# A change to a kernel

A Trainium2 kernel in Tile. Each change is traced through the code before it is run; then its result is given, and at the end why.

## The inputs

From the reference program:

~~~python
kernel_name = 'mk_hybrid_d1_jaxref_r8_71bbf6'
~~~

The reference program's inputs, by name, type and shape:

~~~text
L0_attn_a_in_features: float32 [8, 512, 128]
L0_attn_a_w_q: float32 [1024, 128]
L0_attn_a_w_k: float32 [1024, 128]
L0_attn_a_w_v: float32 [1024, 128]
L0_attn_a_w_o: float32 [128, 1024]
L0_attn_b_Wq: float32 [16, 128, 64]
L0_attn_b_Wk: float32 [16, 128, 64]
L0_attn_b_Wv: float32 [16, 128, 64]
L0_attn_b_Wo: float32 [1024, 128]
L0_attn_b_gamma: float32 [128]
L0_attn_b_beta: float32 [128]
L0_ffn_Win: float32 [128, 64]
L0_ffn_bin_: float32 [64]
L0_ffn_W1: float32 [64, 16]
L0_ffn_b1: float32 [64, 16]
L0_ffn_W2: float32 [64, 16]
L0_ffn_b2: float32 [64]
L0_ffn_Wout: float32 [64, 128]
L0_ffn_bout: float32 [128]
~~~

## The kernel

This version passes the check below.

~~~python
from contextlib import ExitStack
import concourse.bass as bass
import concourse.tile as tile
from concourse import act_sets
from concourse import mybir
from concourse.masks import make_identity
from concourse._compat import with_exitstack
FP = mybir.dt.float32
HP = mybir.dt.float16
BF = mybir.dt.bfloat16
AF = mybir.ActivationFunctionType
ALU = mybir.AluOpType
AX = mybir.AxisListType
PSUM = bass.MemoryType.PSUM
NEG = -1.0e30
BIG = 3.0e38
ACT_SET = [t.name for t in act_sets.SETS].index("natural_log_exp_and_others")
TCOPTS = dict(schedule_with_timeline_sim=True)
WS = 64.0
SIDE_PER = 1
A_WAIT = 8
W_LN = 3
W_Y = 2
W_T = 2
T_POST = 20
T_PREB = 20
T_PREA = 36
T_PREV = 40
W_V = 3
W_P = 4
QKB = 4
G1_HEAD = 6
G1_RATE = 2
T_PREB0 = 34
LEAD = 20
HI = "p"
LAG = 2
MS = 16.0
@with_exitstack
def block_kernel(
    ctx: ExitStack,
    tc: tile.TileContext,
    x: bass.AP,
    a_wq: bass.AP,
    a_wk: bass.AP,
    a_wv: bass.AP,
    a_wo: bass.AP,
    b_wq: bass.AP,
    b_wk: bass.AP,
    b_wv: bass.AP,
    b_wo: bass.AP,
    gamma: bass.AP,
    beta: bass.AP,
    f_win: bass.AP,
    f_bin: bass.AP,
    f_w1: bass.AP,
    f_b1: bass.AP,
    f_w2: bass.AP,
    f_b2: bass.AP,
    f_wout: bass.AP,
    f_bout: bass.AP,
    out: bass.AP,
):
    nc = tc.nc
    B, S, D = x.shape
    H, _, E = b_wq.shape
    NCH = S // 128
    NP = H // 2
    INNER = f_w1.shape[1]
    M = f_win.shape[1]
    HK = INNER // 2
    NB = NCH * (NCH + 1) // 2
    OFF = [128 * (i * (i + 1) // 2) for i in range(NCH)]
    TOT = NB * 128
    const = ctx.enter_context(tc.tile_pool(name="const", bufs=1))
    psS = ctx.enter_context(tc.tile_pool(name="psS", bufs=3, space=PSUM))
    psM = ctx.enter_context(tc.tile_pool(name="psM", bufs=2, space=PSUM))
    psO = ctx.enter_context(tc.tile_pool(name="psO", bufs=1, space=PSUM))
    psF = ctx.enter_context(tc.tile_pool(name="psF", bufs=1, space=PSUM))
    psY = ctx.enter_context(tc.tile_pool(name="psY", bufs=1, space=PSUM))
    xpool = ctx.enter_context(tc.tile_pool(name="x", bufs=1))
    xs = {}
    def load(b):
        xs[b] = xpool.tile([128, NCH, D], FP, name=f"x{b}", tag=f"x_{b % 3}")
        nc.sync.dma_start(out=xs[b], in_=x[b].rearrange("(c p) d -> p c d", p=128))
    load(0)
    nc.scalar.add_instruction(
        mybir.InstLoadActFuncSet(
            name=nc.get_next_instruction_name(), act_func_set_id=ACT_SET, ins=[], outs=[]
        )
    )
    ident = const.tile([128, 128], FP, name="ident")
    make_identity(nc, ident)
    maskf = const.tile([128, 128], FP, name="maskf")
    nc.gpsimd.memset(maskf, 0.0)
    nc.gpsimd.affine_select(
        maskf, maskf, pattern=[[-1, 128]], compare_op=ALU.is_ge, fill=NEG, base=0,
        channel_multiplier=1,
    )
    mask = const.tile([128, S], BF, name="mask")
    nc.vector.memset(mask[:, : S - 128], 0.0)
    nc.vector.tensor_copy(mask[:, S - 128 :], maskf)
    MH = const.tile([128, D], HP, name="MH")
    ML = const.tile([128, D], HP, name="ML")
    GH = const.tile([128, D], HP, name="GH")
    GL = const.tile([128, D], HP, name="GL")
    wq = [const.tile([128, H * E], HP, name=f"wq{i}") for i in range(2)]
    wk = [const.tile([128, H * E], HP, name=f"wk{i}") for i in range(2)]
    wv = [const.tile([128, H * E], HP, name=f"wv{i}") for i in range(2)]
    wo = const.tile([128, NP, D], FP, name="wo")
    win2 = const.tile([128, 2, M], FP, name="win2")
    w1p = const.tile([128, HK], FP, name="w1p")
    b1p = const.tile([128, HK], FP, name="b1p")
    w2p = const.tile([128, HK], FP, name="w2p")
    b2p = const.tile([128, 1], FP, name="b2p")
    binp = const.tile([128, 1], FP, name="binp")
    wout2 = const.tile([128, D], FP, name="wout2")
    bout3 = const.tile([3, NCH, D], HP, name="bout3")
    ones3 = const.tile([3, 128], HP, name="ones3")
    nc.vector.memset(ones3, 1.0)
    gammab = const.tile([128, D], FP, name="gammab")
    betab = const.tile([128, D], FP, name="betab")
    sm = ctx.enter_context(tc.tile_pool(name="sm", bufs=4))
    yp = ctx.enter_context(tc.tile_pool(name="yp", bufs=2))
    ytp = ctx.enter_context(tc.tile_pool(name="ytp", bufs=2))
    qkp = ctx.enter_context(tc.tile_pool(name="qk", bufs=2))
    ppool = ctx.enter_context(tc.tile_pool(name="pp", bufs=3))
    fp_ = ctx.enter_context(tc.tile_pool(name="ffn", bufs=2))
    def flat(t):
        return t.rearrange("p a b -> p (a b)")
    def wait(n):
        for _ in range(n):
            yield
    def ln_stats(src, eps):
        st = sm.tile([128, NCH, 6], FP, name="st")
        mv = sm.tile([128, NCH, 2], FP, name="mv", bufs=6)
        rs = sm.tile([128, NCH], FP, name="rs", bufs=6)
        ve = sm.tile([128, NCH], FP, name="ve")
        nw = sm.tile([128, NCH], FP, name="nw")
        for c in range(NCH):
            nc.vector.bn_stats(st[:, c, :], src[:, c, :])
        for c in range(NCH):
            nc.vector.bn_aggr(mv[:, c, :], st[:, c, :])
        nc.vector.tensor_scalar(ve, mv[:, :, 1], eps, None, ALU.add)
        nc.scalar.activation(rs, ve, AF.Ln)
        nc.scalar.activation(rs, rs, AF.Exp, scale=-0.5)
        yield from wait(W_LN)
        nc.vector.tensor_tensor(nw, rs, rs, ALU.mult)
        nc.vector.tensor_tensor(nw, nw, ve, ALU.mult)
        nc.vector.tensor_scalar(nw, nw, -0.5, 1.5, ALU.mult, ALU.add)
        nc.vector.tensor_tensor(rs, rs, nw, ALU.mult)
        return mv, rs
    def layernorm(src, dst, eps):
        mv, rs = yield from ln_stats(src, eps)
        for c in range(NCH):
            nc.vector.tensor_scalar(
                dst[:, c, :], src[:, c, :], mv[:, c, 0:1], rs[:, c : c + 1], ALU.subtract, ALU.mult
            )
        yield from wait(W_Y)
    def transposed(y):
        p = psM.tile([128, 512], FP, name="yT", tag="psM")
        for c in range(NCH):
            nc.tensor.transpose(p[:, c * 128 : c * 128 + 128], y[:, c, :], ident)
        return p
    def split(dst_hi, dst_lo, p):
        nc.scalar.copy(dst_hi, p)
        nc.vector.tensor_tensor(dst_lo, p, dst_hi, ALU.subtract)
    def softmax(scores, scale, den):
        pt = ppool.tile([128, TOT], FP, name="P")
        nmx = sm.tile([128, NCH], FP, name="nmx")
        for i in reversed(range(NCH)):
            w = 128 * (i + 1)
            ps = psS.tile([128, 512], FP, name="ps", tag="psS")
            scores(ps, i, w)
            seg = pt[:, OFF[i] : OFF[i] + w]
            nc.vector.tensor_tensor_reduce(
                out=seg, in0=ps[:, :w], in1=mask[:, S - w :], scale=-scale, scalar=BIG,
                op0=ALU.add, op1=ALU.min, accum_out=nmx[:, i : i + 1],
            )
            nc.scalar.activation(
                seg, seg, AF.Exp, bias=nmx[:, i : i + 1], scale=-1.0,
                accum_out=None if den is None else den[:, i : i + 1],
            )
            yield
        phl = phlp.tile([128, 2, TOT], HP, name="phl")
        k = cnt[0] % len(HI)
        cnt[0] += 1
        if HI[k] == "a":
            nc.scalar.copy(phl[:, 0, :], pt)
        elif HI[k] == "v":
            nc.vector.tensor_copy(phl[:, 0, :], pt)
        else:
            nc.gpsimd.tensor_scalar(phl[:, 0, :], pt, 1.0, 0.0, ALU.mult, ALU.add)
        nc.gpsimd.tensor_tensor(phl[:, 1, :], pt, phl[:, 0, :], ALU.subtract)
        if den is None:
            pT = ptp.tile([128, 2 * NB, 128], HP, name="pT")
        else:
            pT = ptp.tile([128, 2 * NB, 128], HP, name="pTa", bufs=1)
        nc.sync.dma_start(pT, phl.rearrange("p a b -> p (a b)"), transpose=True)
        return pT
    def ffn(xb, dst):
        y = yp.tile([128, NCH, D], FP, name="yf", tag="y")
        yield from layernorm(xb, y, 1e-5)
        p = transposed(y)
        yT = ytp.tile([128, S], FP, name="yfT", bufs=1)
        nc.scalar.copy(yT, p)
        yield from wait(W_T)
        s = psF.tile([128, 512], FP, name="sf", tag="psF")
        nc.tensor.matmul(s, flat(win2), yT, start=True, stop=True)
        g = fp_.tile([128, S], FP, name="g", bufs=1)
        for k in range(HK):
            r = fp_.tile([128, S], FP, name="r")
            nc.scalar.activation(r, s, AF.Relu, bias=b1p[:, k : k + 1], scale=w1p[:, k : k + 1])
            if k == 0:
                nc.vector.tensor_scalar(g, r, w2p[:, 0:1], b2p[:, 0:1], ALU.mult, ALU.add)
            else:
                nc.vector.scalar_tensor_tensor(g, r, w2p[:, k : k + 1], g, ALU.mult, ALU.add)
            yield
        po = psF.tile([128, 512], FP, name="fo", tag="psF")
        for c in range(NCH):
            nc.tensor.matmul(
                po[:, c * 128 : c * 128 + 128], g[:, c * 128 : c * 128 + 128], wout2,
                start=(c == 0), stop=False, skip_group_check=True,
            )
        nc.tensor.matmul(
            po, ones3, bout3.rearrange("k a b -> k (a b)"), start=False, stop=True, skip_group_check=True
        )
        nc.vector.tensor_tensor(flat(dst), po, flat(xb), ALU.add)
        yield
    state = {}
    cnt = [0]
    x2s = {}
    a_done = set()
    def pre_a(b):
        if b + 1 < B and b > 0:
            load(b + 1)
        y = yp.tile([128, NCH, D], FP, name="ya", tag="y")
        yield from layernorm(xs[b], y, 1e-5)
        p = transposed(y)
        yh = ytp.tile([128, S], HP, name="yaH", tag="yH", bufs=1)
        yl = ytp.tile([128, S], HP, name="yaL", tag="yL", bufs=1)
        split(yh, yl, p)
        yield from wait(W_T)
        pq = psM.tile([128, 512], FP, name="pq", tag="psM")
        for k, (w, m) in enumerate(((MH, yh), (MH, yl), (ML, yh))):
            nc.tensor.matmul(pq, w, m, start=(k == 0), stop=(k == 2))
        qh = qkp.tile([128, S], HP, name="qaH", bufs=1)
        ql = qkp.tile([128, S], HP, name="qaL", bufs=1)
        split(qh, ql, pq)
        yield from wait(W_T)
        pv = psM.tile([128, 512], FP, name="pv", tag="psM")
        for c in range(NCH):
            sl = slice(c * 128, c * 128 + 128)
            for k, (w, m) in enumerate(((yh, GH), (yl, GH), (yh, GL))):
                nc.tensor.matmul(pv[:, sl], w[:, sl], m, start=(k == 0), stop=(k == 2))
        vh = ytp.tile([128, S], HP, name="vaH", bufs=1)
        vl = ytp.tile([128, S], HP, name="vaL", bufs=1)
        split(vh, vl, pv)
        yield from wait(W_T)
        def scores(ps, i, w):
            sl = slice(i * 128, i * 128 + 128)
            for k, (a, m) in enumerate(((qh, yh), (ql, yh), (qh, yl))):
                nc.tensor.matmul(ps[:, :w], a[:, sl], m[:, :w], start=(k == 0), stop=(k == 2))
        den = sm.tile([128, NCH], FP, name="den")
        pT = yield from softmax(scores, 1.0 / (32.0 * MS), den)
        rd = sm.tile([128, NCH], FP, name="rd")
        nc.vector.tensor_scalar(rd, den, WS, None, ALU.mult)
        nc.vector.reciprocal(rd, rd)
        yield from wait(A_WAIT)
        po = psO.tile([128, 512], FP, name="poa", tag="psO")
        for i in range(NCH):
            n = 3 * (i + 1)
            k = 0
            for j in range(i + 1):
                blk = OFF[i] // 128 + j
                for hl, v in ((0, vh), (0, vl), (1, vh)):
                    nc.tensor.matmul(
                        po[:, i * 128 : i * 128 + 128], pT[:, hl * NB + blk, :],
                        v[:, j * 128 : j * 128 + 128], start=(k == 0), stop=(k == n - 1),
                    )
                    k += 1
        x1 = xpool.tile([128, NCH, D], FP, name=f"x1_{b}", tag="x1")
        for i in range(NCH):
            nc.vector.scalar_tensor_tensor(
                x1[:, i, :], po[:, i * 128 : i * 128 + 128], rd[:, i : i + 1], xs[b][:, i, :],
                ALU.mult, ALU.add,
            )
        yield
        x2s[b] = xpool.tile([128, NCH, D], FP, name=f"x2_{b}", tag=f"x2_{b % 3}")
        yield from ffn(x1, x2s[b])
        a_done.add(b)
    def pre_b(b):
        while b not in a_done:
            yield
        x2 = x2s[b]
        yb = yp.tile([128, NCH, D], FP, name="yb", tag="yb", bufs=2)
        yield from layernorm(x2, yb, 1e-5)
        p = transposed(yb)
        yh = ytp.tile([128, S], HP, name="ybH", tag="ybH")
        yl = ytp.tile([128, S], HP, name="ybL", tag="ybL")
        split(yh, yl, p)
        yield from wait(W_T)
        state[b] = [x2, yb, yh, yl]
    def pre_v(b):
        while b not in state:
            yield
        yh, yl = state[b][2:]
        VH = vpool.tile([128, NCH, H, E + 1], HP, name="VH")
        VL = vpool.tile([128, NCH, H, E], HP, name="VL")
        nc.gpsimd.memset(VH[:, :, :, E : E + 1], WS)
        state[b] += [VH, VL]
        for c in range(NCH):
            for g in range(2):
                sl = slice(c * 128, c * 128 + 128)
                gs = slice(g * 512, g * 512 + 512)
                pv = psM.tile([128, 512], FP, name="pvb", tag="psM")
                for k, (a, m) in enumerate(((yh, wv[0]), (yl, wv[0]), (yh, wv[1]))):
                    nc.tensor.matmul(pv, a[:, sl], m[:, gs], start=(k == 0), stop=(k == 2))
                hs = slice(g * 8, g * 8 + 8)
                split(VH[:, c, hs, :E], VL[:, c, hs, :], pv.rearrange("p (h e) -> p h e", e=E))
                yield from wait(W_V)
    def proj(b, p):
        while b not in state:
            yield
        yh, yl = state[b][2:4]
        ws = slice(p * 128, p * 128 + 128)
        hl = {}
        for nm, w in (("q", wq), ("k", wk)):
            hi = qkp.tile([128, S], HP, name=f"{nm}H", bufs=2 if nm == "q" else QKB)
            lo = qkp.tile([128, S], HP, name=f"{nm}L", bufs=2 if nm == "k" else QKB)
            pq = psM.tile([128, 512], FP, name=f"p{nm}", tag="psM")
            for k, (a, m) in enumerate(((w[0], yh), (w[0], yl), (w[1], yh))):
                nc.tensor.matmul(pq, a[:, ws], m, start=(k == 0), stop=(k == 2))
            split(hi, lo, pq)
            hl[nm] = (hi, lo)
            if nm == "q":
                yield from wait(W_P)
        qH, qL = hl["q"]
        kH, kL = hl["k"]
        QA = qkp.tile([128, 2, S], HP, name="QA", bufs=QKB)
        KA = qkp.tile([128, 2, S], HP, name="KA", bufs=QKB)
        for h in range(2):
            r = slice(64 * h, 64 * h + 64)
            nc.sync.dma_start(out=QA[0:64, h], in_=qH[r])
            nc.sync.dma_start(out=QA[64:128, h], in_=qH[r])
            nc.sync.dma_start(out=KA[0:64, h], in_=kH[r])
            nc.sync.dma_start(out=KA[64:128, h], in_=kL[r])
        pend[(b, p)] = (QA, KA, qL, kH)
    def soft(b, p):
        QA, KA, qL, kH = pend.pop((b, p))
        pTs = []
        for h in range(2):
            r = slice(64 * h, 64 * h + 64)
            def scores(ps, i, w):
                sl = slice(i * 128, i * 128 + 128)
                nc.tensor.matmul(ps[:, :w], QA[:, h, sl], KA[:, h, :w], start=True, stop=False)
                nc.tensor.matmul(ps[:, :w], qL[r, sl], kH[r, :w], start=False, stop=True)
            pTs.append((yield from softmax(scores, 1.0 / (8.0 * WS * WS), None)))
        pend2[(b, p)] = pTs
    def apply(b, p):
        if p == 0:
            pys[b] = psY.tile([128, 512], FP, name="py", tag="psY")
        py = pys[b]
        VH, VL = state[b][4:]
        pTs = pend2.pop((b, p))
        on = otp.tile([128, NCH, 2 * E], FP, name="on")
        for h in range(2):
            po = psO.tile([128, NCH, E + 1], FP, name="pob", tag="psO")
            hd = 2 * p + h
            for i in range(NCH):
                for j in range(i + 1):
                    blk = OFF[i] // 128 + j
                    nc.tensor.matmul(
                        po[:, i, :], pTs[h][:, blk, :], VH[:, j, hd, :], start=(j == 0), stop=False
                    )
                    nc.tensor.matmul(
                        po[:, i, :E], pTs[h][:, blk, :], VL[:, j, hd, :], start=False, stop=False
                    )
                    nc.tensor.matmul(
                        po[:, i, :], pTs[h][:, NB + blk, :], VH[:, j, hd, :], start=False, stop=(j == i)
                    )
                yield
            rd = sm.tile([128, NCH], FP, name="rdb")
            nc.vector.reciprocal(rd, po[:, :, E])
            nc.vector.tensor_tensor(
                on[:, :, h * E : h * E + E], po[:, :, :E],
                rd.unsqueeze(2).to_broadcast([128, NCH, E]), ALU.mult,
            )
        pt = transposed(on)
        oT = otp.tile([128, S], FP, name="oT")
        nc.scalar.copy(oT, pt)
        yield
        for c in range(NCH):
            sl = slice(c * 128, c * 128 + 128)
            nc.tensor.matmul(
                py[:, sl], oT[:, sl], wo[:, p, :], start=(p == 0 and c == 0), stop=(p == NP - 1),
                skip_group_check=True,
            )
        if p == NP - 1:
            z = yp.tile([128, NCH, D], FP, name="z", tag="z", bufs=1)
            nc.vector.tensor_tensor(flat(z), py, flat(state[b][1]), ALU.add)
            zs[b] = z
    def post(b):
        x2 = x2s[b]
        z = zs[b]
        nc.gpsimd.tensor_tensor(x2, x2, betab.unsqueeze(1).to_broadcast([128, NCH, D]), ALU.add)
        mv, rs = yield from ln_stats(z, 1e-3)
        x3 = xpool.tile([128, NCH, D], FP, name=f"x3_{b}", tag="x3")
        for c in range(NCH):
            nc.vector.scalar_tensor_tensor(
                z[:, c, :], z[:, c, :], mv[:, c, 0:1], gammab, ALU.subtract, ALU.mult
            )
        for c in range(NCH):
            nc.vector.scalar_tensor_tensor(
                x3[:, c, :], z[:, c, :], rs[:, c : c + 1], x2[:, c, :], ALU.mult, ALU.add
            )
        yield
        yield from ffn(x3, x3)
        nc.sync.dma_start(out=out[b].rearrange("(c p) d -> p c d", p=128), in_=x3)
    def chain(*gs):
        for g in gs:
            yield from g
    pend, pend2, pys, zs = {}, {}, {}, {}
    def drain(*gs):
        for g in gs:
            for _ in g:
                pass
    with tc.tile_pool(name="wld", bufs=1) as wp:
        OC = a_wq.shape[0] // 128
        aq = wp.tile([128, OC, D], FP, name="aq")
        ak = wp.tile([128, OC, D], FP, name="ak")
        av = wp.tile([128, OC, D], FP, name="av")
        ao = wp.tile([128, OC * 128], FP, name="ao")
        nc.sync.dma_start(out=aq, in_=a_wq.rearrange("(c p) d -> p c d", p=128))
        nc.scalar.dma_start(out=ak, in_=a_wk.rearrange("(c p) d -> p c d", p=128))
        nc.sync.dma_start(out=av, in_=a_wv.rearrange("(c p) d -> p c d", p=128))
        nc.scalar.dma_start(out=ao, in_=a_wo)
        load(1)
        wraw = []
        for i, w in enumerate((b_wq, b_wk, b_wv)):
            t = wp.tile([128, H, E], FP, name=f"wraw{i}")
            nc.scalar.dma_start(out=t, in_=w.rearrange("h d e -> d h e"))
            wraw.append(t)
        nc.scalar.dma_start(out=wo, in_=b_wo.rearrange("(c p) d -> p c d", p=128))
        for hh in range(2):
            r = slice(64 * hh, 64 * hh + 64)
            nc.sync.dma_start(out=win2[:, hh, :], in_=f_win)
            nc.sync.dma_start(out=w1p[r, :], in_=f_w1[:, hh * HK : hh * HK + HK])
            nc.sync.dma_start(out=b1p[r, :], in_=f_b1[:, hh * HK : hh * HK + HK])
            nc.sync.dma_start(out=w2p[r, :], in_=f_w2[:, hh * HK : hh * HK + HK])
            nc.sync.dma_start(out=binp[r, :], in_=f_bin.unsqueeze(1))
            nc.sync.dma_start(out=wout2[r, :], in_=f_wout)
        nc.vector.memset(b2p, 0.0)
        nc.sync.dma_start(out=b2p[0:64, :], in_=f_b2.unsqueeze(1))
        bt = wp.tile([1, 3, D], FP, name="bt")
        bh = wp.tile([1, 3, NCH, D], HP, name="bh")
        nc.sync.dma_start(out=bt[:, 0, :], in_=f_bout.unsqueeze(0))
        for k in range(3):
            nc.vector.tensor_copy(bh[:, k], bt[:, k : k + 1, :].to_broadcast([1, NCH, D]))
            if k < 2:
                nc.vector.tensor_tensor(bt[:, k + 1, :], bt[:, k, :], bh[:, k, 0, :], ALU.subtract)
            nc.sync.dma_start(out=bout3[k : k + 1], in_=bh[:, k])
        nc.sync.dma_start(out=gammab, in_=gamma.partition_broadcast(128))
        nc.sync.dma_start(out=betab, in_=beta.partition_broadcast(128))
        g0 = pre_a(0)
        for _ in range(W_LN + W_Y):
            next(g0)
        pm = psM.tile([128, 512], FP, name="pm", tag="psM")
        for c in range(OC):
            nc.tensor.matmul(pm[:, :D], aq[:, c, :], ak[:, c, :], start=(c == 0), stop=(c == OC - 1))
        nc.scalar.activation(MH, pm[:, :D], AF.Copy, scale=MS)
        nc.vector.scalar_tensor_tensor(ML, pm[:, :D], MS, MH, ALU.mult, ALU.subtract)
        aoT = wp.tile([128, OC, 128], FP, name="aoT")
        for g in range(2):
            pt = psM.tile([128, 512], FP, name="pt", tag="psM")
            for k in range(4):
                c = g * 4 + k
                nc.tensor.transpose(pt[:, k * 128 : k * 128 + 128], ao[:, c * 128 : c * 128 + 128], ident)
            nc.vector.tensor_copy(aoT[:, g * 4 : g * 4 + 4, :].rearrange("p a b -> p (a b)"), pt)
        pg = psM.tile([128, 512], FP, name="pg", tag="psM")
        for c in range(OC):
            nc.tensor.matmul(pg[:, :D], av[:, c, :], aoT[:, c, :], start=(c == 0), stop=(c == OC - 1))
        nc.scalar.activation(GH, pg[:, :D], AF.Copy, scale=WS)
        nc.vector.scalar_tensor_tensor(GL, pg[:, :D], WS, GH, ALU.mult, ALU.subtract)
        for _ in range(2 * W_T):
            next(g0)
        nc.vector.scalar_tensor_tensor(b1p, w1p, binp, b1p, ALU.mult, ALU.add)
        for t, w in zip(wraw, (wq, wk, wv)):
            tf = t.rearrange("p h e -> p (h e)")
            nc.scalar.activation(w[0], tf, AF.Copy, scale=WS)
            nc.vector.scalar_tensor_tensor(w[1], tf, WS, w[0], ALU.mult, ALU.subtract)
    vpool = ctx.enter_context(tc.tile_pool(name="vp", bufs=2))
    ptp = ctx.enter_context(tc.tile_pool(name="ptp", bufs=6))
    phlp = ctx.enter_context(tc.tile_pool(name="phl", bufs=3))
    otp = ctx.enter_context(tc.tile_pool(name="otp", bufs=2))
    units = [(b, p) for b in range(B) for p in range(NP)]
    NU = len(units)
    drain(g0, pre_b(0), proj(0, 0))
    g1 = pre_a(1)
    for _ in range(G1_HEAD):
        next(g1)
    start = {}
    def at(t, g):
        start.setdefault(t, []).append(g)
    for u in range(NU):
        b, p = units[u]
        if u >= LAG:
            pass
        at(8 * (u + LAG), apply(b, p))
        at(8 * u, soft(b, p))
        if u > 0:
            at(max(0, 8 * u - LEAD), proj(b, p))
    for b in range(B):
        t0 = 64 * b
        if b > 0:
            at(t0 + T_POST, post(b - 1))
        if b + 1 < B:
            at(t0 + (T_PREB if b else T_PREB0), pre_b(b + 1))
            at(t0 + T_PREV, pre_v(b + 1))
        if b + 2 < B:
            at(t0 + T_PREA, pre_a(b + 2))
    live = [pre_v(0)]
    t = 0
    while live or t <= max(start):
        live = start.get(t, []) + live
        live = [g for g in live if next(g, 0) is None]
        for _ in range(G1_RATE):
            next(g1, None)
        t += 1
    drain(post(B - 1))
_INS = [
    'L0_attn_a_in_features', 'L0_attn_a_w_q', 'L0_attn_a_w_k', 'L0_attn_a_w_v', 'L0_attn_a_w_o',
    'L0_attn_b_Wq', 'L0_attn_b_Wk', 'L0_attn_b_Wv', 'L0_attn_b_Wo', 'L0_attn_b_gamma', 'L0_attn_b_beta',
    'L0_ffn_Win', 'L0_ffn_bin_', 'L0_ffn_W1', 'L0_ffn_b1', 'L0_ffn_W2', 'L0_ffn_b2', 'L0_ffn_Wout', 'L0_ffn_bout',
]
_OUTS = [((8, 512, 128), 'float32')]
def kernel(**inputs):
    import numpy as _np
    import concourse.bacc as _bacc
    import concourse.tile as _tile
    from concourse import mybir as _mybir
    from concourse.bass_utils import run_bass_kernel_spmd as _run
    nc = _bacc.Bacc("TRN2", target_bir_lowering=False, num_devices=1)
    arrays, args = {}, []
    for name in _INS:
        a = _np.ascontiguousarray(inputs[name])
        arrays[f"in_{name}_dram"] = a
        args.append(nc.dram_tensor(f"in_{name}_dram", a.shape, _mybir.dt.from_np(a.dtype), kind="ExternalInput").ap())
    for i, (shape, dtype) in enumerate(_OUTS):
        dt = _mybir.dt.from_np(_np.dtype(dtype))
        args.append(nc.dram_tensor(f"out_{i}_dram", shape, dt, kind="ExternalOutput").ap())
    with _tile.TileContext(nc, **TCOPTS) as tc:
        block_kernel(tc, *args)
    r = _run(nc, [arrays], core_ids=[0])
    got = tuple(r.results[0][f"out_{i}_dram"] for i in range(len(_OUTS)))
    return got[0]
~~~

## The check

Each version is built for the chip and then run in the instruction-level simulator with its race detector on. The run must end, and the outputs must be finite and agree with the reference within bounds. A version can fail by a data race, a semaphore race, a deadlock, NaN or inf, wrong values, a read of memory that it has not written, or a refusal by the build. The simulator fills memory that was never written with NaN and refuses most reads of bytes that still belong to an earlier tile. Tile gives a tile its slot at its first write; tiles of one tag take their slots in the order in which the code first writes them, while other ready work may be reordered; a deadlock over slots is found when the kernel is built.

## Change 1, to the kernel above

~~~diff
--- before.py
+++ after.py
@@ -22,20 +22,28 @@
 W_LN = 3
 W_Y = 2
 W_T = 2
+W_D = 5
 T_POST = 20
 T_PREB = 20
 T_PREA = 36
 T_PREV = 40
 W_V = 3
 W_P = 4
-QKB = 4
+QKB = 3
+YENG = "a"
+YHI = "a"
+PPB = 3
+PHB = 3
+PTB = 6
 G1_HEAD = 6
 G1_RATE = 2
 T_PREB0 = 34
 LEAD = 20
 HI = "p"
 LAG = 2
+PR = dict(proj=0, soft=0, apply=0, side=0)
 MS = 16.0
+MB = 16.0
 @with_exitstack
 def block_kernel(
     ctx: ExitStack,
@@ -104,11 +112,11 @@
     ML = const.tile([128, D], HP, name="ML")
     GH = const.tile([128, D], HP, name="GH")
     GL = const.tile([128, D], HP, name="GL")
-    wq = [const.tile([128, H * E], HP, name=f"wq{i}") for i in range(2)]
-    wk = [const.tile([128, H * E], HP, name=f"wk{i}") for i in range(2)]
+    wm = [const.tile([128, H, D], HP, name=f"wm{i}") for i in range(2)]
     wv = [const.tile([128, H * E], HP, name=f"wv{i}") for i in range(2)]
     wo = const.tile([128, NP, D], FP, name="wo")
-    win2 = const.tile([128, 2, M], FP, name="win2")
+    winH = const.tile([128, 2, M], HP, name="winH")
+    winL = const.tile([128, 2, M], HP, name="winL")
     w1p = const.tile([128, HK], FP, name="w1p")
     b1p = const.tile([128, HK], FP, name="b1p")
     w2p = const.tile([128, HK], FP, name="w2p")
@@ -124,7 +132,7 @@
     yp = ctx.enter_context(tc.tile_pool(name="yp", bufs=2))
     ytp = ctx.enter_context(tc.tile_pool(name="ytp", bufs=2))
     qkp = ctx.enter_context(tc.tile_pool(name="qk", bufs=2))
-    ppool = ctx.enter_context(tc.tile_pool(name="pp", bufs=3))
+    ppool = ctx.enter_context(tc.tile_pool(name="pp", bufs=PPB))
     fp_ = ctx.enter_context(tc.tile_pool(name="ffn", bufs=2))
     def flat(t):
         return t.rearrange("p a b -> p (a b)")
@@ -152,11 +160,28 @@
         return mv, rs
     def layernorm(src, dst, eps):
         mv, rs = yield from ln_stats(src, eps)
-        for c in range(NCH):
-            nc.vector.tensor_scalar(
-                dst[:, c, :], src[:, c, :], mv[:, c, 0:1], rs[:, c : c + 1], ALU.subtract, ALU.mult
-            )
+        nb = sm.tile([128, NCH], FP, name="nb")
+        nc.vector.scalar_tensor_tensor(nb, mv[:, :, 0], -1.0, rs, ALU.mult, ALU.mult)
+        for c in range(NCH):
+            if YENG == "a":
+                nc.scalar.activation(
+                    dst[:, c, :], src[:, c, :], AF.Identity, bias=nb[:, c : c + 1], scale=rs[:, c : c + 1]
+                )
+            else:
+                nc.vector.tensor_scalar(
+                    dst[:, c, :], src[:, c, :], rs[:, c : c + 1], nb[:, c : c + 1], ALU.mult, ALU.add
+                )
         yield from wait(W_Y)
+    def turned(y, **kw):
+        yhl = yp.tile([128, 2, S], HP, name="yhl")
+        if YHI == "a":
+            nc.scalar.copy(yhl[:, 0, :], flat(y))
+        else:
+            nc.gpsimd.tensor_scalar(yhl[:, 0, :], flat(y), 1.0, 0.0, ALU.mult, ALU.add)
+        nc.gpsimd.tensor_tensor(yhl[:, 1, :], flat(y), yhl[:, 0, :], ALU.subtract)
+        yT = ytp.tile([128, 2 * NCH, 128], HP, **kw)
+        nc.sync.dma_start(yT, flat(yhl), transpose=True)
+        return flat(yT[:, :NCH, :]), flat(yT[:, NCH:, :])
     def transposed(y):
         p = psM.tile([128, 512], FP, name="yT", tag="psM")
         for c in range(NCH):
@@ -201,12 +226,11 @@
     def ffn(xb, dst):
         y = yp.tile([128, NCH, D], FP, name="yf", tag="y")
         yield from layernorm(xb, y, 1e-5)
-        p = transposed(y)
-        yT = ytp.tile([128, S], FP, name="yfT", bufs=1)
-        nc.scalar.copy(yT, p)
-        yield from wait(W_T)
+        fh, fl = turned(y, name="yfT", bufs=1)
+        yield from wait(W_D)
         s = psF.tile([128, 512], FP, name="sf", tag="psF")
-        nc.tensor.matmul(s, flat(win2), yT, start=True, stop=True)
+        for k, (w, m) in enumerate(((winH, fh), (winL, fh), (winH, fl))):
+            nc.tensor.matmul(s, flat(w), m, start=(k == 0), stop=(k == 2))
         g = fp_.tile([128, S], FP, name="g", bufs=1)
         for k in range(HK):
             r = fp_.tile([128, S], FP, name="r")
@@ -236,11 +260,8 @@
             load(b + 1)
         y = yp.tile([128, NCH, D], FP, name="ya", tag="y")
         yield from layernorm(xs[b], y, 1e-5)
-        p = transposed(y)
-        yh = ytp.tile([128, S], HP, name="yaH", tag="yH", bufs=1)
-        yl = ytp.tile([128, S], HP, name="yaL", tag="yL", bufs=1)
-        split(yh, yl, p)
-        yield from wait(W_T)
+        yh, yl = turned(y, name="yaT", bufs=1)
+        yield from wait(W_D)
         pq = psM.tile([128, 512], FP, name="pq", tag="psM")
         for k, (w, m) in enumerate(((MH, yh), (MH, yl), (ML, yh))):
             nc.tensor.matmul(pq, w, m, start=(k == 0), stop=(k == 2))
@@ -295,11 +316,8 @@
         x2 = x2s[b]
         yb = yp.tile([128, NCH, D], FP, name="yb", tag="yb", bufs=2)
         yield from layernorm(x2, yb, 1e-5)
-        p = transposed(yb)
-        yh = ytp.tile([128, S], HP, name="ybH", tag="ybH")
-        yl = ytp.tile([128, S], HP, name="ybL", tag="ybL")
-        split(yh, yl, p)
-        yield from wait(W_T)
+        yh, yl = turned(yb, name="ybT")
+        yield from wait(W_D)
         state[b] = [x2, yb, yh, yl]
     def pre_v(b):
         while b not in state:
@@ -323,39 +341,26 @@
         while b not in state:
             yield
         yh, yl = state[b][2:4]
-        ws = slice(p * 128, p * 128 + 128)
-        hl = {}
-        for nm, w in (("q", wq), ("k", wk)):
-            hi = qkp.tile([128, S], HP, name=f"{nm}H", bufs=2 if nm == "q" else QKB)
-            lo = qkp.tile([128, S], HP, name=f"{nm}L", bufs=2 if nm == "k" else QKB)
-            pq = psM.tile([128, 512], FP, name=f"p{nm}", tag="psM")
-            for k, (a, m) in enumerate(((w[0], yh), (w[0], yl), (w[1], yh))):
-                nc.tensor.matmul(pq, a[:, ws], m, start=(k == 0), stop=(k == 2))
-            split(hi, lo, pq)
-            hl[nm] = (hi, lo)
-            if nm == "q":
+        qh = qkp.tile([128, 2, S], HP, name="qH", bufs=QKB)
+        ql = qkp.tile([128, 2, S], HP, name="qL", bufs=QKB)
+        for h in range(2):
+            pq = psM.tile([128, 512], FP, name="pq", tag="psM")
+            for k, (w, m) in enumerate(((wm[0], yh), (wm[0], yl), (wm[1], yh))):
+                nc.tensor.matmul(pq, w[:, 2 * p + h, :], m, start=(k == 0), stop=(k == 2))
+            split(qh[:, h, :], ql[:, h, :], pq)
+            if h == 0:
                 yield from wait(W_P)
-        qH, qL = hl["q"]
-        kH, kL = hl["k"]
-        QA = qkp.tile([128, 2, S], HP, name="QA", bufs=QKB)
-        KA = qkp.tile([128, 2, S], HP, name="KA", bufs=QKB)
-        for h in range(2):
-            r = slice(64 * h, 64 * h + 64)
-            nc.sync.dma_start(out=QA[0:64, h], in_=qH[r])
-            nc.sync.dma_start(out=QA[64:128, h], in_=qH[r])
-            nc.sync.dma_start(out=KA[0:64, h], in_=kH[r])
-            nc.sync.dma_start(out=KA[64:128, h], in_=kL[r])
-        pend[(b, p)] = (QA, KA, qL, kH)
+        pend[(b, p)] = (qh, ql)
     def soft(b, p):
-        QA, KA, qL, kH = pend.pop((b, p))
+        qh, ql = pend.pop((b, p))
+        yh, yl = state[b][2:4]
         pTs = []
         for h in range(2):
-            r = slice(64 * h, 64 * h + 64)
             def scores(ps, i, w):
                 sl = slice(i * 128, i * 128 + 128)
-                nc.tensor.matmul(ps[:, :w], QA[:, h, sl], KA[:, h, :w], start=True, stop=False)
-                nc.tensor.matmul(ps[:, :w], qL[r, sl], kH[r, :w], start=False, stop=True)
-            pTs.append((yield from softmax(scores, 1.0 / (8.0 * WS * WS), None)))
+                for k, (a, m) in enumerate(((qh, yh), (ql, yh), (qh, yl))):
+                    nc.tensor.matmul(ps[:, :w], a[:, h, sl], m[:, :w], start=(k == 0), stop=(k == 2))
+            pTs.append((yield from softmax(scores, 1.0 / (8.0 * MB), None)))
         pend2[(b, p)] = pTs
     def apply(b, p):
         if p == 0:
@@ -442,9 +447,10 @@
             nc.scalar.dma_start(out=t, in_=w.rearrange("h d e -> d h e"))
             wraw.append(t)
         nc.scalar.dma_start(out=wo, in_=b_wo.rearrange("(c p) d -> p c d", p=128))
+        winr = wp.tile([128, 2, M], FP, name="winr")
         for hh in range(2):
             r = slice(64 * hh, 64 * hh + 64)
-            nc.sync.dma_start(out=win2[:, hh, :], in_=f_win)
+            nc.sync.dma_start(out=winr[:, hh, :], in_=f_win)
             nc.sync.dma_start(out=w1p[r, :], in_=f_w1[:, hh * HK : hh * HK + HK])
             nc.sync.dma_start(out=b1p[r, :], in_=f_b1[:, hh * HK : hh * HK + HK])
             nc.sync.dma_start(out=w2p[r, :], in_=f_w2[:, hh * HK : hh * HK + HK])
@@ -485,13 +491,37 @@
         for _ in range(2 * W_T):
             next(g0)
         nc.vector.scalar_tensor_tensor(b1p, w1p, binp, b1p, ALU.mult, ALU.add)
-        for t, w in zip(wraw, (wq, wk, wv)):
-            tf = t.rearrange("p h e -> p (h e)")
-            nc.scalar.activation(w[0], tf, AF.Copy, scale=WS)
-            nc.vector.scalar_tensor_tensor(w[1], tf, WS, w[0], ALU.mult, ALU.subtract)
+        nc.vector.tensor_scalar(w1p, w1p, 1.0 / WS, None, ALU.mult)
+        nc.scalar.activation(flat(winH), flat(winr), AF.Copy, scale=WS)
+        nc.vector.scalar_tensor_tensor(flat(winL), flat(winr), WS, flat(winH), ALU.mult, ALU.subtract)
+        tf = flat(wraw[2])
+        nc.scalar.activation(wv[0], tf, AF.Copy, scale=WS)
+        nc.vector.scalar_tensor_tensor(wv[1], tf, WS, wv[0], ALU.mult, ALU.subtract)
+        wT = []
+        for i in range(2):
+            t = wp.tile([128, NP, D], FP, name=f"wT{i}")
+            tf = flat(wraw[i])
+            for g in range(NP // 4):
+                pt = psM.tile([128, 512], FP, name="ptw", tag="psM")
+                for k in range(4):
+                    c = g * 4 + k
+                    nc.tensor.transpose(pt[:, k * 128 : k * 128 + 128], tf[:, c * 128 : c * 128 + 128], ident)
+                (nc.scalar.copy if i else nc.vector.tensor_copy)(flat(t[:, g * 4 : g * 4 + 4, :]), pt)
+            wT.append(t)
+        for g in range(H // 4):
+            pt = psM.tile([128, NCH, D], FP, name="pmb", tag="psM")
+            h = g % 2
+            ps = slice(g // 2 * 4, g // 2 * 4 + 4)
+            r = slice(64 * h, 64 * h + 64)
+            for k in range(4):
+                p = g // 2 * 4 + k
+                nc.tensor.matmul(pt[:, k, :], wT[0][r, p, :], wT[1][r, p, :], start=True, stop=True)
+            hi, lo = [w.rearrange("d (p t) j -> d p t j", t=2)[:, ps, h, :] for w in wm]
+            nc.scalar.activation(hi, pt, AF.Copy, scale=MB)
+            nc.vector.scalar_tensor_tensor(lo, pt, MB, hi, ALU.mult, ALU.subtract)
     vpool = ctx.enter_context(tc.tile_pool(name="vp", bufs=2))
-    ptp = ctx.enter_context(tc.tile_pool(name="ptp", bufs=6))
-    phlp = ctx.enter_context(tc.tile_pool(name="phl", bufs=3))
+    ptp = ctx.enter_context(tc.tile_pool(name="ptp", bufs=PTB))
+    phlp = ctx.enter_context(tc.tile_pool(name="phl", bufs=PHB))
     otp = ctx.enter_context(tc.tile_pool(name="otp", bufs=2))
     units = [(b, p) for b in range(B) for p in range(NP)]
     NU = len(units)
@@ -500,16 +530,14 @@
     for _ in range(G1_HEAD):
         next(g1)
     start = {}
-    def at(t, g):
-        start.setdefault(t, []).append(g)
+    def at(t, g, k="side"):
+        start.setdefault(t, []).append((g, PR[k]))
     for u in range(NU):
         b, p = units[u]
-        if u >= LAG:
-            pass
-        at(8 * (u + LAG), apply(b, p))
-        at(8 * u, soft(b, p))
+        at(8 * (u + LAG), apply(b, p), "apply")
+        at(8 * u, soft(b, p), "soft")
         if u > 0:
-            at(max(0, 8 * u - LEAD), proj(b, p))
+            at(max(0, 8 * u - LEAD), proj(b, p), "proj")
     for b in range(B):
         t0 = 64 * b
         if b > 0:
@@ -519,11 +547,16 @@
             at(t0 + T_PREV, pre_v(b + 1))
         if b + 2 < B:
             at(t0 + T_PREA, pre_a(b + 2))
-    live = [pre_v(0)]
+    live = [(pre_v(0), 0)]
     t = 0
+    def step(g, pr):
+        if pr:
+            with tc.high_priority(offset=pr):
+                return next(g, 0) is None
+        return next(g, 0) is None
     while live or t <= max(start):
         live = start.get(t, []) + live
-        live = [g for g in live if next(g, 0) is None]
+        live = [g for g in live if step(*g)]
         for _ in range(G1_RATE):
             next(g1, None)
         t += 1
~~~

### Trace

1. Hunks in order.
- Constants: `W_D=5`, `QKB` 4→3, `YENG`, `YHI`, `PPB/PHB/PTB` (old values), `PR` all zero, `MB=16`.
- `wq`, `wk` replaced by `wm[0..1]` [128,H,D] fp16; `win2` by `winH`, `winL`.
- `layernorm`: new `nb`, ScalarE Identity with pointer bias and scale.
- `turned`: tag `yhl` in `yp`, a DMA transpose into `ytp`.
- `ffn`, `pre_a`, `pre_b` use `turned`; `sf` becomes three fp16 matmuls.
- `proj`, `soft`: tags `qH`, `qL` [128,2,S]; scores taken against `yh`, `yl`.
- Setup: `winr`, `w1p` rescaled, `wT0/1`, psM tiles `ptw`, `pmb`.
- Scheduler: `step`. With every priority 0, `tc.high_priority` is never traced.

2. Shapes. B=8, S=512, D=128, NCH=4. `pre_v` gives H=16, E=64, NP=8, and `L0_ffn_Win` [128, 64] gives M=64. OC=8 from the `aoT` loop. NB=10, TOT=1280.

3. `layernorm`. `nb = (mean·-1)·rs`, and the activation gives `src·rs + nb = (src-mean)·rs`, the old value. The Trainium skill, "ScalarE: Activation LUTs", says identity is in every table set and that scale and bias may be [128,1] pointers. `nb` is written whole before its four reads.

4. `turned` layout. `flat(yhl)` is [128,1024]: eight 128-column blocks, hi for c=0..3, then lo. `yT` is [128,8,128], the block form of `pT` ([128,20,128] from [128,2560]). `pre_a` uses `pT[:, hl*NB+blk, :]` as the transpose of input block `hl*NB+blk`, which fixes the meaning: `yT[d,k,t]=yhl[t,128k+d]`. So `yT[:, :4]` flattened is hiᵀ indexed by token c·128+t. The Trainium skill, "DMA: Bandwidth & Descriptors", requires HWDGE, 2-byte data, an SBUF destination and a partition count that is a multiple of 16; `nc.sync`, fp16 and 128 partitions meet these. Its warning on two transposing streams is closed because every transpose is issued from SP. The GpSimd subtract touches SBUF only.

5. FFN scale. `s` now equals WS·(Winᵀy). `b1p = w1p·binp + b1p` is traced before `w1p *= 1/WS`, so the bias uses the unscaled `w1p`, and `relu(s·w1/64 + b1p)` is unchanged. Does `ffn` read these before they are written? Setup advances `g0` nine times: 3 in `W_LN`, 2 in `W_Y`, then 4 of the 5 `W_D` yields. `g0` is still parked after `turned`, so `ffn` and the `MH` reads are traced after setup.

6. `wm` indices. `flat(wraw[i])` is [d, h·64+e]; block c holds heads 2c and 2c+1, so `wT[i][r,p,:]` with `r=64h..64h+64` is Wᵀ of head 2p+h. g=0: h=0, p=0..3. g=1: h=1, p=0..3. g=2: h=0, p=4..7. g=3: h=1, p=4..7. The view `"d (p t) j"[:, ps, h, :]` addresses head 2p+h, so all 16 heads are written. The product is `pt[d,k,j]=Σe Wq[d,e]Wk[j,e]`. In `proj`, `pq[j,t]=MB·Σd M[d,j]y[t,d]`, and the scores give MB·q·k, undone by `1/(8·MB)`. fp16 range: `wm` holds 16·M and `qh` about 16·|My|; the weights are not printed, and overflow at 65504 needs a projected value above 4000.

7. PSUM row tiles in `pmb`. The four matmuls into one `pt` share one `r`, hence one row tile per bank. Each is a single start/stop group on its own 128 columns, so no accumulation is interrupted, as with `pv` in `pre_a`. Can g=0 (rows 0–63) and g=1 (rows 64–127) share a bank? They are different live tiles. When g=2 reuses a psM slot, it waits on the release after the ScalarE and VectorE reads. The removed `soft` mix of a K=128 and a K=64 matmul in one bank is gone.

8. psM slots in setup. Before, `g0` held `yT` and `pq` between setup tiles; now `pm`, `pt`×2, `pg`, `ptw`×4, `pmb`×4 each have readers traced directly behind them. Two slots rotate without a cycle.

9. `qH`/`qL` with three slots. `proj(u)` starts at max(0, 8u−20) and writes at once when `state[b]` exists. `soft(u)` starts at 8u, yields 8 times, last scores at 8u+7. Slot reuse: `proj(u+3)` first writes at 8u+4, while `soft(u)` still has reads traced at 8u+4..8u+7. Is that a cycle? The write `nc.scalar.copy(qh[:,0,:], pq)` of unit u+3 needs the release of unit u's `qh`, which needs the remaining score matmuls of `soft(u)`. Those need `psS` slots, freed by the VectorE reduce, which needs `P` and `nmx` slots, freed through ScalarE Exp and GpSimd. None needs a tile of unit u+3. Concretely at u=0: units 0,1,2 hold the slots at t=0; `proj(3)` at t=4 is the fourth. In the old code `QA` was written at 8u+8 with four slots, so this wait is new. Tile keeps first-write order within a tag and may move other ready work ahead, so Exp and matmuls of `soft(u)` can be placed before the stalled copy.

10. What the stalled `proj(u+3)` holds. Its `pq` occupies one psM slot at 8u+4; its second `pq` is at 8u+8. Other psM users in the window (`transposed(on)` of `apply(u−2)`, `pvb`, `pre_a`, and at u=0 the second `pq` of `proj(1)` and `proj(2)`) take the other slot or queue behind. Does `soft(u)` h=1 depend on psM? It needs a `P` slot (3), freed by `phl` writes; `phl` (3) is freed by the transpose into `pT` (6). The `pT` tiles of unit u h=0, traced at 8u+4, make at most six live (units u−2, u−1, and u h=0 is the fifth). `P` for u h=1 needs only an older `P` converted, whose `pT` awaits `apply` of units u−3 or earlier; those psM tiles are written before the stalled `pq`. The chain ends in earlier work, so no cycle forms.

11. `ybT` lifetime, two slots. `soft` now reads it until t=64b+63. `pre_b(b+2)` starts at 64(b+1)+20, later than that. `yaT` (1 slot) is last read by the scores of `pre_a(b)`, before `pre_a(b+1)` writes. `yhl` (2 slots) is freed by its own DMA; `yfT` by the three matmuls.

12. SBUF per partition, change only. Const: `wm` 8 KiB against `wq/wk` 8; `winH/L` equal to `win2`. `yhl` +4 KiB. `ytp`: `yfT`, `yaT`, `ybT` 2+2+4, as before. `qk`: old 4+2... exactly `qH` 2, `qL` 4, `kH` 4, `kL` 2, `QA` 8, `KA` 8 = 28 KiB; new 6+6 = 12. Net −12 KiB. `wld` gains 8.5 KiB, less than the 12 freed. PSUM stays at 3+2+1+1+1 banks; `pmb` is 2 KiB.

13. Precision. hi+lo fp16 pairs keep about 22 bits; each triple drops only lo·lo, the scheme of branch A.

14. Weighing. No wrong index, unwritten read or illegal operand was found. The riskiest point is the fourth `qH` write at 8u+4 waiting on reads traced later; step 10 shows those reads depend only on earlier work. The riskiest new access is `yT` feeding matmuls, ordered through the tile dependency on `nc.sync.dma_start(yT, flat(yhl), transpose=True)`. A slot deadlock at build remains the residual possibility; a pass is expected.

Verdict before the run: it passes the check (chance of passing: 73 in 100).

### Result

The version passed the check.

## Why change 1 passed

A near version failed with a data race:

~~~text
PsumBankConflict: PSUM bank conflict (core 0): PE WRITE(pmb_279) and the earlier PE WRITE(pmb_279) both use PSUM bank 3, partitions 0-31, and nothing orders them: the earlier instruction is PE instruction #41 and engine PE is only synchronized with PE instructions through #36. PSUM collision: two Tensor Engine matmuls from different row tiles (stationary operands at SBUF partitions 0 and 64, tiling mode 64x128) write the same PSUM bank quadrant (partitions 0-127 and 0-127) without ordering. The PE array runs different row tiles of one tiling mode concurrently; on trn2 this is NRT error 1004 (PSUM_COLLISION) at 4 or more fp32 columns per matmul and silently wrong sums at 1-2 columns.
[cut]
~~~

From that version to this one:

~~~diff
--- before.py
+++ after.py
@@ -510,17 +510,14 @@
             wT.append(t)
         for g in range(H // 4):
-            pt = psM.tile([128, 512], FP, name="pmb", tag="psM")
+            pt = psM.tile([128, NCH, D], FP, name="pmb", tag="psM")
+            h = g % 2
+            ps = slice(g // 2 * 4, g // 2 * 4 + 4)
+            r = slice(64 * h, 64 * h + 64)
             for k in range(4):
-                hd = g * 4 + k
-                r = slice(64 * (hd % 2), 64 * (hd % 2) + 64)
-                nc.tensor.matmul(
-                    pt[:, k * 128 : k * 128 + 128], wT[0][r, hd // 2, :], wT[1][r, hd // 2, :],
-                    start=True, stop=True,
-                )
-            hs = slice(g * 4, g * 4 + 4)
-            nc.scalar.activation(flat(wm[0][:, hs, :]), pt, AF.Copy, scale=MB)
-            nc.vector.scalar_tensor_tensor(
-                flat(wm[1][:, hs, :]), pt, MB, flat(wm[0][:, hs, :]), ALU.mult, ALU.subtract
-            )
+                p = g // 2 * 4 + k
+                nc.tensor.matmul(pt[:, k, :], wT[0][r, p, :], wT[1][r, p, :], start=True, stop=True)
+            hi, lo = [w.rearrange("d (p t) j -> d p t j", t=2)[:, ps, h, :] for w in wm]
+            nc.scalar.activation(hi, pt, AF.Copy, scale=MB)
+            nc.vector.scalar_tensor_tensor(lo, pt, MB, hi, ALU.mult, ALU.subtract)
     vpool = ctx.enter_context(tc.tile_pool(name="vp", bufs=2))
     ptp = ctx.enter_context(tc.tile_pool(name="ptp", bufs=PTB))
~~~

The tightest place is the `pmb` loop that builds `wm`. Each matmul contracts over 64 partitions, `wT[0][r, p, :]` with `r` starting at 0 or 64, so the two halves are different row tiles. The rule comes from the Trainium skill, "PSUM — Partial Sum Buffer": different row tiles may not access one PSUM bank at the same time, and software must keep them apart. The message states the same rule.

In the near version `r = slice(64 * (hd % 2), 64 * (hd % 2) + 64)` sat inside the `k` loop, so the four matmuls into one `pmb` tile alternated between partitions 0 and 64. The message reports two PE writes of `pmb_279` in bank 3, stationary operands at partitions 0 and 64, nothing ordering them. It does not give `k`; likely an adjacent pair.

The passing version sets `h = g % 2` and `r` outside the `k` loop, so each `pmb` tile sees one row tile. Tiles of g and g+1 are separate psM tiles, and a reused slot waits for the ScalarE and VectorE reads. The view `[:, ps, h, :]` places the results at heads 2p+h. A chip run of either version: not run.

The trace in hindsight. The forecast was right. Step 7 decided it: one `r` per `pt`.

Step 11, "before `pre_a(b+1)` writes": true, though the step gave no ticks. `pre_a(0)` is drained before `g1` starts. The last scores of `pre_a(1)` are traced at its 18th step, t=5, and `pre_a(2)` starts at t=36 and writes `yaT` at t=41. Later `pre_a` calls start 64 ticks apart and finish their scores 17 ticks after starting.

Step 8, "`g0` held `yT` and `pq` between setup tiles": false of the old code, without effect on the verdict. Both were traced after `pg`, the last psM tile of the old setup, each with its `split` directly behind it.

Step 12, "`wld` gains 8.5 KiB, less than the 12 freed": during `wld` the net freed is 16−4 = 12, so this holds.

Steps 9 and 10 rested on Tile reordering past the stalled `qH` copy; the pass settles that no slot deadlock forms. Step 6 rested on unprinted weights; the pass settles fp16 range for these inputs. Step 14 ranked `qH` above `pmb`.

To carry over. Where a change adds matmuls that contract over fewer than 128 partitions, list the start partition of the stationary operand for every matmul writing one PSUM tile. Matmuls of one tiling mode with different start partitions that write the same PSUM bank quadrant need separate PSUM tiles or ordering.
